# A change to a kernel

A Trainium2 kernel in Tile. Each change is traced through the code before it is run; then its result is given, and at the end why.

## The inputs

From the reference program:

~~~python
kernel_name = 'mk_conv_preact_d2_conv_nchw32_f4a4f8'
def setup_inputs(seed: int = 0):
    np.random.seed(seed)
    _w = jnp.asarray
    def _rec_inputs():
        import jax
        import jax.numpy as jnp
        _gk = jax.random.key(seed)
        x = 0.007807 + 0.1251 * jax.random.normal(jax.random.fold_in(_gk, 1), (32, 32, 128, 128), jnp.float32)
        return x
    x = _rec_inputs()
    def _L0_conv_setup():
        import jax, jax.numpy as jnp
        import numpy as np
        NUM_ITER = 5
        B_S, C, N_C = (32, 32, 128)
        key = jax.random.key(seed)
        X = jax.random.normal(key, (B_S, C, N_C, N_C), dtype=jnp.float32)
        A = jnp.einsum('bcij,bckj->bcik', X, X) / N_C
        A = A + 0.001 * jnp.eye(N_C, dtype=jnp.float32)
        return {'A': A}
    _L0_conv_all = _L0_conv_setup()
    _L0_conv_in = {k: v for k, v in _L0_conv_all.items() if k in ()}
    del _L0_conv_all
    def _L1_conv_setup():
        import jax, jax.numpy as jnp
        import numpy as np
        M1 = 32
        M2 = 32
        key = jax.random.key(seed)
        k1, k2, k3 = jax.random.split(key, 3)
        in_ch, out_ch = (32, 32)
        scale = 1.0 / (in_ch * out_ch)
        x = jax.random.normal(k1, (8, in_ch, 256, 256), dtype=jnp.float32)
        weights1 = scale * jax.random.uniform(k2, (in_ch, out_ch, M1, M2), dtype=jnp.float32)
        weights2 = scale * jax.random.uniform(k3, (in_ch, out_ch, M1, M2), dtype=jnp.float32)
        return {'x': x, 'weights1': weights1, 'weights2': weights2}
    _L1_conv_all = _L1_conv_setup()
    _L1_conv_in = {k: v for k, v in _L1_conv_all.items() if k in ('weights1', 'weights2', )}
    del _L1_conv_all
    return {
        "x": x,
        "L1_conv_weights1": _L1_conv_in["weights1"],
        "L1_conv_weights2": _L1_conv_in["weights2"],
    }
~~~

## The kernel

This version passes the check below. Lines that stand in the diff are not repeated here, as marked.

~~~python
from contextlib import ExitStack
import concourse.bass as bass
import concourse.tile as tile
from concourse import mybir
from concourse.masks import make_identity
from concourse._compat import with_exitstack
F32 = mybir.dt.float32
AF = mybir.ActivationFunctionType
ALU = mybir.AluOpType
AX = mybir.AxisListType
PSUM = bass.MemoryType.PSUM
DRAM = bass.MemoryType.DRAM
P = 128
B = 32
# ... lines 15 to 362 stand in the diff
    n = np.arange(P)
# ... lines 364 to 390 stand in the diff
~~~

## The check

Each version is built for the chip and then run in the instruction-level simulator with its race detector on. The run must end, and the outputs must be finite and agree with the reference within bounds. A version can fail by a data race, a semaphore race, a deadlock, NaN or inf, wrong values, a read of memory that it has not written, or a refusal by the build. The simulator fills memory that was never written with NaN and refuses most reads of bytes that still belong to an earlier tile. Tile gives a tile its slot at its first write; tiles of one tag take their slots in the order in which the code first writes them, while other ready work may be reordered; a deadlock over slots is found when the kernel is built.

## Change 1, to the kernel above

~~~diff
--- before.py
+++ after.py
@@ -15,348 +15,467 @@
 C = 32
 G = 16
 LANES = 4
-NSTEPS = 5
+GROUPS = (26, 6)
+QA = 3 + 12 ** (1 / 3)
+QR = 2 * QA - 9
+QD = 39 / QA
 EPS = 1e-5
-KIN = 16
+K = 64
+KK = 16
 L = 32
-T_FH = slice(0, 128)
-T_FW = slice(128, 192)
-T_IW = slice(192, 448)
-T_IH = slice(448, 576)
+T_FW = slice(0, 64)
+T_FH = slice(64, 192)
+T_IH = slice(192, 448)
+T_IW = slice(448, 576)
 T_COLS = 576
 @with_exitstack
 def conv_preact_kernel(
     ctx: ExitStack,
     tc: tile.TileContext,
     x: bass.AP,
-    w1: bass.AP,
-    w2: bass.AP,
+    xt_in: bass.AP,
+    wk: bass.AP,
     table: bass.AP,
     out: bass.AP,
 ):
     nc = tc.nc
     const = ctx.enter_context(tc.tile_pool(name="const", bufs=1))
     dram = ctx.enter_context(tc.tile_pool(name="dram", bufs=1, space=DRAM))
-    spec = ctx.enter_context(tc.tile_pool(name="spec", bufs=1))
     tab = const.tile([P, T_COLS], F32, name="tab")
     nc.sync.dma_start(out=tab, in_=table)
     ident = const.tile([P, P], F32, name="ident")
     make_identity(nc, ident)
-    eye15 = const.tile([P, 4, P], F32, name="eye15")
-    for j in range(4):
-        nc.vector.tensor_scalar_mul(eye15[:, j, :], ident, 1.5)
+    eyes = {}
+    for name, f in (("eye15", 1.5), ("eye_d", QD), ("eye_q", 36 / 16)):
+        eyes[name] = const.tile([P, 4, P], F32, name=name)
+        for j in range(4):
+            nc.vector.tensor_scalar_mul(eyes[name][:, j, :], ident, f)
     avg_mean = const.tile([P, P], F32, name="avg_mean")
     nc.vector.memset(avg_mean, -1.0 / 512)
     avg_q = const.tile([P, P], F32, name="avg_q")
     nc.vector.memset(avg_q, 1.0 / (P * P))
+    avg_v = const.tile([P, 1], F32, name="avg_v")
+    nc.vector.memset(avg_v, 0.5 / (P * P))
+    avg_0 = const.tile([P, 1], F32, name="avg_0")
+    nc.vector.memset(avg_0, -P * P / 512)
     mid = [dram.tile([P, C, P], F32, name=f"mid{b}", tag=f"mid{b}") for b in range(B)]
-    xs = spec.tile([P, KIN, L, B], F32, name="xs")
-    with ExitStack() as phase:
-        xp = phase.enter_context(tc.tile_pool(name="xp", bufs=3))
-        up = phase.enter_context(tc.tile_pool(name="up", bufs=1))
-        nsp = phase.enter_context(tc.tile_pool(name="nsp", bufs=8))
-        small = phase.enter_context(tc.tile_pool(name="small", bufs=2))
-        ps_ns = phase.enter_context(tc.tile_pool(name="ps_ns", bufs=5, space=PSUM))
-        ps_ax = phase.enter_context(tc.tile_pool(name="ps_ax", bufs=2, space=PSUM))
-        ps_st = phase.enter_context(tc.tile_pool(name="ps_st", bufs=1, space=PSUM))
-        def root(v, n, tag, f=1.0):
-            s0 = small.tile([P, n], F32, tag=f"{tag}_s0", name=f"{tag}_s0")
-            nc.scalar.activation(s0, v, AF.Sqrt, scale=1.0 / (f * f))
-            q = small.tile([P, n], F32, tag=f"{tag}_q", name=f"{tag}_q")
-            nc.vector.reciprocal(q, s0)
-            nc.vector.tensor_mul(q, q, v)
-            nc.vector.scalar_tensor_tensor(q, q, 1.0 / (f * f), s0, ALU.mult, ALU.add)
-            s = small.tile([P, n], F32, tag=f"{tag}_s", name=f"{tag}_s")
-            nc.vector.tensor_scalar_mul(s, q, 0.5 * f)
-            return s
-        def stats(st, tag):
-            f = st.rearrange("p (g c) (e t) -> p g (c e) t", c=2, t=3)
-            ms = small.tile([P, G], F32, tag=f"{tag}_ms", name=f"{tag}_ms")
-            nc.vector.tensor_reduce(ms, f[:, :, :, 1], AX.X, ALU.add)
-            pm = ps_st.tile([P, 64], F32, tag="st", name=f"{tag}_pm")
-            nc.tensor.matmul(pm[:, 0:G], avg_mean, ms, start=True, stop=True)
-            nm = small.tile([P, G], F32, tag=f"{tag}_nm", name=f"{tag}_nm")
-            nc.vector.tensor_copy(nm, pm[:, 0:G])
-            d = small.tile([P, G, 4], F32, tag=f"{tag}_d", name=f"{tag}_d")
-            nc.vector.tensor_tensor(
-                d, f[:, :, :, 1], nm[:, :, None].to_broadcast([P, G, 4]), ALU.add
-            )
-            nc.vector.tensor_mul(d, d, d)
-            nc.vector.scalar_tensor_tensor(
-                d, d, 64.0, f[:, :, :, 2], ALU.mult, ALU.add
-            )
-            q = small.tile([P, C], F32, tag=f"{tag}_qs", name=f"{tag}_qs")
-            nc.vector.tensor_reduce(
-                q, d.rearrange("p g (c e) -> p (g c) e", e=2), AX.X, ALU.add
-            )
-            pq = ps_st.tile([P, 64], F32, tag="st", name=f"{tag}_pq")
-            nc.tensor.matmul(pq[:, 0:C], avg_q, q, start=True, stop=True)
-            return nm, pq[:, 0:C]
-        def prep(b, made):
-            xt = xp.tile([P, C, P], F32, tag="xt", name=f"xt{b}")
-            for i in range(4):
-                nc.sync.dma_start(
-                    out=xt[:, 8 * i : 8 * i + 8, :],
-                    in_=x[b, 8 * i : 8 * i + 8].rearrange("c h w -> h c w"),
-                )
-            yield
-            st = small.tile([P, C, 6], F32, tag="a_st", name=f"a_st{b}")
-            for c in range(C):
-                nc.vector.bn_stats(st[:, c, :], xt[:, c, :])
-                if c % 8 == 7:
+    xs = [dram.tile([KK, P, n, 32], F32, name=f"xs{i}", tag=f"xs{i}") for i, n in enumerate(GROUPS)]
+    od = [
+        dram.tile([n, 2, K, 16, L], F32, name=f"od{i}", tag=f"od{i}") for i, n in enumerate(GROUPS)
+    ]
+    where = [(i, b) for i, n in enumerate(GROUPS) for b in range(n)]
+    sets = ctx.enter_context(tc.tile_pool(name="sets", bufs=1))
+    stp = ctx.enter_context(tc.tile_pool(name="stp", bufs=2))
+    up = ctx.enter_context(tc.tile_pool(name="up", bufs=1))
+    sp = ctx.enter_context(tc.tile_pool(name="sp", bufs=2))
+    small = ctx.enter_context(tc.tile_pool(name="small", bufs=2))
+    modes = ctx.enter_context(tc.tile_pool(name="modes", bufs=1))
+    inv = ctx.enter_context(tc.tile_pool(name="inv", bufs=1))
+    ps_ns = ctx.enter_context(tc.tile_pool(name="ps_ns", bufs=5, space=PSUM))
+    ps_ax = ctx.enter_context(tc.tile_pool(name="ps_ax", bufs=3, space=PSUM))
+    wts = [modes.tile([P, 4, 4, 4, C], F32, name=f"wt{i}") for i in range(2)]
+    xks = [modes.tile([P, B, 32], F32, name=f"xk{i}") for i in range(2)]
+    for t in wts + xks:
+        nc.gpsimd.memset(t, 0.0)
+    def bank(pool=None):
+        if pool is None:
+            pool = ps_ax
+        return pool.tile([P, 4, P], F32, tag="ps", name="ps")
+    def root(v, n, tag, f=1.0):
+        s0 = small.tile([P, n], F32, tag=f"{tag}_s0", name=f"{tag}_s0")
+        nc.scalar.activation(s0, v, AF.Sqrt, scale=1.0 / (f * f))
+        q = small.tile([P, n], F32, tag=f"{tag}_q", name=f"{tag}_q")
+        nc.vector.reciprocal(q, s0)
+        nc.vector.tensor_mul(q, q, v)
+        nc.vector.scalar_tensor_tensor(q, q, 1.0 / (f * f), s0, ALU.mult, ALU.add)
+        s = small.tile([P, n], F32, tag=f"{tag}_s", name=f"{tag}_s")
+        nc.vector.tensor_scalar_mul(s, q, 0.5 * f)
+        return s
+    def moments(st, tag):
+        f = st.rearrange("p (g c) (e t) -> p g (c e) t", c=2, t=3)
+        ms = small.tile([P, G], F32, tag=f"{tag}_ms", name=f"{tag}_ms")
+        nc.vector.tensor_reduce(ms, f[:, :, :, 1], AX.X, ALU.add)
+        pm = bank()[:, 0, 0:G]
+        nc.tensor.matmul(pm, avg_mean, ms, start=True, stop=True)
+        nm = small.tile([P, G], F32, tag=f"{tag}_nm", name=f"{tag}_nm")
+        nc.vector.tensor_copy(nm, pm)
+        d = small.tile([P, G, 4], F32, tag=f"{tag}_d", name=f"{tag}_d")
+        nc.vector.tensor_tensor(
+            d, f[:, :, :, 1], nm[:, :, None].to_broadcast([P, G, 4]), ALU.add
+        )
+        nc.vector.tensor_mul(d, d, d)
+        nc.vector.scalar_tensor_tensor(d, d, 64.0, f[:, :, :, 2], ALU.mult, ALU.add)
+        return ms, nm, d
+    def prep(b, made):
+        st = small.tile([P, C, 6], F32, tag="a_st", name=f"a_st{b}")
+        tiles = []
+        def load(i):
+            t = stp.tile([P, 8, P], F32, tag="xs", name=f"xs{b}_{i}")
+            nc.sync.dma_start(out=t, in_=xt_in[b, :, 8 * i : 8 * i + 8, :])
+            tiles.append(t)
+        load(0)
+        yield
+        for i in range(4):
+            if i < 3:
+                load(i + 1)
+            for c in range(8):
+                nc.vector.bn_stats(st[:, 8 * i + c, :], tiles[i][:, c, :])
+                if c % 4 == 3:
                     yield
-            nm, pq = stats(st, "a")
-            yield
-            v = small.tile([P, C + G], F32, tag="a_v", name=f"a_v{b}")
-            nc.vector.tensor_copy(v[:, 0:C], pq)
-            vg = small.tile([P, G], F32, tag="a_vg", name=f"a_vg{b}")
-            nc.vector.tensor_reduce(
-                vg, v[:, 0:C].rearrange("p (g c) -> p g c", c=2), AX.X, ALU.add
-            )
-            nc.vector.tensor_scalar(v[:, C:], vg, 0.5, EPS, ALU.mult, ALU.add)
-            s = root(v, C + G, "a_r")
-            inv = small.tile([P, C + G], F32, tag="a_inv", name=f"a_inv{b}")
-            nc.vector.reciprocal(inv, s)
-            yield
-            sc = small.tile([P, C], F32, tag="a_sc", name=f"a_sc{b}")
-            nc.vector.tensor_scalar_mul(sc, inv[:, 0:C], 1.0 / P)
-            n = small.tile([P, G, 2], F32, tag="a_n", name=f"a_n{b}")
-            nc.vector.tensor_tensor(
-                n,
-                s[:, 0:C].rearrange("p (g c) -> p g c", c=2),
-                inv[:, C:, None].to_broadcast([P, G, 2]),
+        _, nm, d = moments(st, "a")
+        q = small.tile([P, C], F32, tag="a_qs", name=f"a_qs{b}")
+        nc.vector.tensor_reduce(
+            q, d.rearrange("p g (c e) -> p (g c) e", e=2), AX.X, ALU.add
+        )
+        pq = bank()[:, 0, 0:C]
+        nc.tensor.matmul(pq, avg_q, q, start=True, stop=True)
+        v = small.tile([P, C + G], F32, tag="a_v", name=f"a_v{b}")
+        nc.vector.tensor_copy(v[:, 0:C], pq)
+        yield
+        vg = small.tile([P, G], F32, tag="a_vg", name=f"a_vg{b}")
+        nc.vector.tensor_reduce(
+            vg, v[:, 0:C].rearrange("p (g c) -> p g c", c=2), AX.X, ALU.add
+        )
+        nc.vector.tensor_scalar(v[:, C:], vg, 0.5, EPS, ALU.mult, ALU.add)
+        s = root(v, C + G, "a_r")
+        inv = small.tile([P, C + G], F32, tag="a_inv", name=f"a_inv{b}")
+        nc.vector.reciprocal(inv, s)
+        yield
+        sc = small.tile([P, C], F32, tag="a_sc", name=f"a_sc{b}")
+        nc.vector.tensor_scalar_mul(sc, inv[:, 0:C], 1.0 / P)
+        n = small.tile([P, G, 2], F32, tag="a_n", name=f"a_n{b}")
+        nc.vector.tensor_tensor(
+            n,
+            s[:, 0:C].rearrange("p (g c) -> p g c", c=2),
+            inv[:, C:, None].to_broadcast([P, G, 2]),
+            ALU.mult,
+        )
+        nn = small.tile([P, C], F32, tag="a_nn", name=f"a_nn{b}")
+        nc.vector.tensor_scalar_mul(nn, n.rearrange("p g c -> p (g c)"), float(P))
+        sn = root(nn, C, "a_t")
+        scr = small.tile([P, C], F32, tag="a_scr", name=f"a_scr{b}")
+        nc.vector.tensor_scalar_mul(scr, sc, QR)
+        off = small.tile([P, G, 2], F32, tag="a_off", name=f"a_off{b}")
+        nc.vector.tensor_tensor(
+            off,
+            scr.rearrange("p (g c) -> p g c", c=2),
+            nm[:, :, None].to_broadcast([P, G, 2]),
+            ALU.mult,
+        )
+        made[b] = (nm, sc, sn, scr, off.rearrange("p g c -> p (g c)"))
+        yield
+    def four(tag, bufs):
+        return sets.tile([P, 4, P], F32, tag=tag, name=tag, bufs=bufs)
+    def taken(ps, tag, bufs=4, f=1.0):
+        t = four(tag, bufs)
+        if f == 1.0:
+            nc.scalar.copy(t, ps)
+        else:
+            nc.scalar.mul(t, ps, f)
+        return t
+    def plus(ps, f, t, tag, bufs=4):
+        s = four(tag, bufs)
+        nc.vector.scalar_tensor_tensor(s, ps, f, t, ALU.mult, ALU.add)
+        return s
+    def products(lhsT, rhs):
+        ps = bank(ps_ns)
+        for j in range(4):
+            nc.tensor.matmul(ps[:, j, :], lhsT[:, j, :], rhs[:, j, :], start=True, stop=True)
+        return ps
+    def transposed(t, pool=None):
+        ps = bank(pool)
+        for j in range(4):
+            nc.tensor.transpose(ps[:, j, :], t[:, j, :], ident)
+        return ps
+    raw = {}
+    def fetch(b, g):
+        xt, t = four("xt", 10), four("b", 5)
+        nc.sync.dma_start(out=xt, in_=xt_in[b, :, 4 * g : 4 * g + 4, :])
+        nc.sync.dma_start(out=t, in_=x[b, 4 * g : 4 * g + 4].rearrange("c h w -> h c w"))
+        raw[b, g] = xt, t
+    def staged(b, g, nm, sc, sn, scr, off):
+        chans = range(4 * g, 4 * g + 4)
+        m = four("x", 5)
+        xt, mb = raw.pop((b, g))
+        for j, c in enumerate(chans):
+            nc.gpsimd.tensor_scalar(
+                m[:, j, :],
+                xt[:, j, :],
+                nm[:, c // 2 : c // 2 + 1],
+                sc[:, c : c + 1],
+                ALU.add,
                 ALU.mult,
             )
-            nn = small.tile([P, C], F32, tag="a_nn", name=f"a_nn{b}")
-            nc.vector.tensor_scalar_mul(nn, n.rearrange("p g c -> p (g c)"), float(P))
-            sn = root(nn, C, "a_t")
-            made[b] = (xt, nm, sc, sn)
+            nc.scalar.activation(
+                mb[:, j, :],
+                mb[:, j, :],
+                AF.Identity,
+                bias=off[:, c : c + 1],
+                scale=scr[:, c : c + 1],
+            )
+        r = four("r", 5)
+        nc.gpsimd.tensor_tensor(r, mb, eyes["eye_d"], ALU.add)
+        return xt, m, mb, r
+    def quartic(m, mb, r):
+        v = plus(products(mb, m), -1 / (QA * QR), m, "v")
+        yield
+        w = plus(transposed(v, ps_ns), -QA, r, "w", 3)
+        yield
+        q = plus(products(v, w), -QA / 16, eyes["eye_q"], "q")
+        yield
+        return q
+    def newton(g, sn, xt, m, mb, r):
+        q = yield from quartic(m, mb, r)
+        y = taken(products(q, m), "y")
+        yield
+        m = taken(products(q, y), "m")
+        yield
+        mb = taken(transposed(m, ps_ns), "mb", 2, QR)
+        r = four("r", 5)
+        nc.gpsimd.tensor_tensor(r, mb, eyes["eye_d"], ALU.add)
+        yield
+        q = yield from quartic(m, mb, r)
+        pw, py = products(q, m), products(q, y)
+        w, y = taken(pw, "t", 3), taken(py, "y4", 2)
+        yield
+        t = plus(products(w, q), -0.5, eyes["eye15"], "t", 3)
+        yield
+        ps = products(t, y)
+        for j in range(4):
+            c = 4 * g + j
+            nc.vector.scalar_tensor_tensor(
+                xt[:, j, :], ps[:, j, :], sn[:, c : c + 1], xt[:, j, :], ALU.mult, ALU.add
+            )
+        yield
+    def forward(b, q, u, st, pair):
+        ps = bank()
+        for i, xt in enumerate(pair):
+            nc.tensor.matmul(ps[64 * i : 64 * i + 64], tab[:, T_FW], xt, start=True, stop=True)
+        sw = four("sw", 2)
+        nc.scalar.copy(sw, ps)
+        for i, xt in enumerate(pair):
+            nc.sync.dma_start(out=mid[b][:, 8 * q + 4 * i : 8 * q + 4 * i + 4, :], in_=xt)
+        yield
+        ps = transposed(sw)
+        for i in range(2):
+            c = 8 * q + 4 * i
+            nc.scalar.copy(
+                u[:, :, :, c : c + 4].rearrange("h s l c -> h (s l) c"),
+                ps[:, :, 64 * i : 64 * i + 64].rearrange("h c m -> h m c"),
+            )
+        yield
+        for i, xt in enumerate(pair):
+            for j in range(4):
+                nc.vector.bn_stats(st[:, 8 * q + 4 * i + j, :], xt[:, j, :])
             yield
-        def bank(pool, tag):
-            return pool.tile([P, 4, P], F32, tag=tag, name=tag)
-        def three_less(ps, tag, bufs):
-            t = nsp.tile([P, 4, P], F32, tag=tag, name=tag, bufs=bufs)
-            nc.vector.scalar_tensor_tensor(t, ps, -0.5, eye15, ALU.mult, ALU.add)
-            return t
-        def taken(ps, tag, bufs):
-            t = nsp.tile([P, 4, P], F32, tag=tag, name=tag, bufs=bufs)
-            nc.scalar.copy(t, ps)
-            return t
-        def products(lhsT, rhs):
-            ps = bank(ps_ns, "ns")
+    def spectrum(b, u, st):
+        uv = u.rearrange("h s (t e l) c -> h s e t (l c)", e=2, l=4)
+        ps = bank()
+        for s in range(2):
+            for e in range(2):
+                nc.tensor.matmul(
+                    ps[64 * e : 64 * e + 64],
+                    tab[:, T_FH.start + s * K : T_FH.start + (s + 1) * K],
+                    uv[:, s, e],
+                    start=(s == 0),
+                    stop=(s == 1),
+                )
+        z = four("sw", 2)
+        nc.scalar.copy(z, ps)
+        yield
+        ms, _, d = moments(st, "b")
+        yield
+        q = small.tile([P, G], F32, tag="b_qs", name=f"b_qs{b}")
+        nc.vector.tensor_reduce(q, d, AX.X, ALU.add)
+        qr = small.tile([P, 4, G, 2], F32, tag="b_qr", name=f"b_qr{b}")
+        nc.vector.tensor_copy(qr, q[:, None, :, None].to_broadcast([P, 4, G, 2]))
+        mr = small.tile([P, G, 2], F32, tag="b_mr", name=f"b_mr{b}")
+        nc.vector.tensor_copy(mr, ms[:, :, None].to_broadcast([P, G, 2]))
+        pv = bank()[:, 0, :]
+        nc.tensor.matmul(
+            pv[:, 0:1], qr.rearrange("p l g c -> p (l g c)"), avg_v, start=True, stop=True
+        )
+        nc.tensor.matmul(
+            pv[0:C, 1:2], mr.rearrange("p g c -> p (g c)"), avg_0, start=True, stop=True
+        )
+        v = small.tile([P, 2], F32, tag="b_v", name=f"b_v{b}")
+        nc.vector.tensor_scalar(v[:, 0:1], pv[:, 0:1], 1.0, EPS, ALU.mult, ALU.add)
+        nc.vector.tensor_copy(v[0:C, 1:2], pv[0:C, 1:2])
+        yield
+        s = root(v[:, 0:1], 1, "b_r", 256.0)
+        r = small.tile([P, 1], F32, tag="b_inv", name=f"b_inv{b}")
+        nc.vector.reciprocal(r, s)
+        yield
+        ps = transposed(z)
+        spec = sp.tile([P, KK, 4, 8], F32, tag="spec", name=f"spec{b}")
+        nc.scalar.activation(
+            spec.rearrange("p k q t -> p t q k"),
+            ps.rearrange("p t (e q k) -> p (t e) q k", e=2, q=4),
+            AF.Identity,
+            scale=r,
+        )
+        nc.vector.scalar_tensor_tensor(
+            spec[0:C, 0, 0, 0:1], v[0:C, 1:2], r[0:C], spec[0:C, 0, 0, 0:1], ALU.mult, ALU.add
+        )
+        yield
+        i, j = where[b]
+        nc.sync.dma_start(
+            out=xs[i][:, :, j, :].rearrange("k p m -> p k m"),
+            in_=spec.rearrange("p k q t -> p k (q t)"),
+        )
+        yield
+    def mode_products(i):
+        n = GROUPS[i]
+        def load(step):
+            kk, h = divmod(step, 2)
+            wt = wts[step % 2]
+            for l4 in range(4):
+                rows = slice(32 * l4, 32 * l4 + 32)
+                nc.sync.dma_start(out=wt[rows, l4], in_=wk[kk, h, rows])
+            if not h:
+                nc.sync.dma_start(out=xks[kk % 2][:, 0:n, :], in_=xs[i][kk])
+        load(0)
+        for step in range(2 * KK):
+            yield
+            kk, h = divmod(step, 2)
+            wt, xk = wts[step % 2], xks[kk % 2]
+            if step + 1 < 2 * KK:
+                load(step + 1)
+            if not h:
+                om = modes.tile([P, C, L], F32, tag="om", name=f"om{i}_{kk}", bufs=2)
+            pm = bank()
+            for t in range(4):
+                for q in range(4):
+                    nc.tensor.matmul(
+                        pm[32 * q : 32 * q + 32, t, :],
+                        xk[:, :, 8 * q + 4 * h + t],
+                        wt[:, :, q, t, :],
+                        start=True,
+                        stop=True,
+                    )
+            src = pm.rearrange("p t (l o) -> p o (t l)", l=4)
+            dst = om[:, :, 16 * h : 16 * h + 16]
+            nc.scalar.copy(dst, src)
+            if h:
+                yield
+                for q in range(4):
+                    nc.sync.dma_start(
+                        out=od[i][:, :, KK * q + kk],
+                        in_=om[32 * q : 32 * q + n].rearrange("b (e o) l -> b e o l", e=2),
+                    )
+        yield
+    def inverse(b):
+        g, n = where[b]
+        ob = inv.tile([P, 16, L], F32, tag="ob", name=f"ob{b}", bufs=2)
+        nc.sync.dma_start(out=ob, in_=od[g][n].rearrange("e k o l -> (e k) o l"))
+        yield
+        for d in range(2):
+            pg = [bank() for _ in range(2)]
             for j in range(4):
-                nc.tensor.matmul(
-                    ps[:, j, :], lhsT[:, j, :], rhs[:, j, :], start=True, stop=True
-                )
-            return ps
-        def transposed(t):
-            ps = bank(ps_ns, "ns")
-            for j in range(4):
-                nc.tensor.transpose(ps[:, j, :], t[:, j, :], ident)
-            return ps
-        def newton(g, xt, nm, sc, sn):
-            chans = range(4 * g, 4 * g + 4)
-            y = nsp.tile([P, 4, P], F32, tag="y", name="y0")
-            for j, c in enumerate(chans):
-                nc.gpsimd.tensor_scalar(
-                    y[:, j, :],
-                    xt[:, c, :],
-                    nm[:, c // 2 : c // 2 + 1],
-                    sc[:, c : c + 1],
-                    ALU.add,
-                    ALU.mult,
-                )
-            yield
-            zt = three_less(transposed(y), "zt", 8)
-            yield
-            y = taken(products(zt, y), "y", 8)
-            yield
-            for _ in range(NSTEPS - 2):
-                t = three_less(products(zt, y), "t", 5)
-                yield
-                tt = taken(transposed(t), "tt", 5)
-                yield
-                py, pz = products(tt, y), products(t, zt)
-                y, zt = taken(py, "y", 8), taken(pz, "zt", 8)
-                yield
-            tt = three_less(products(y, zt), "tt", 5)
-            yield
-            ps = products(tt, y)
-            for j, c in enumerate(chans):
-                nc.vector.scalar_tensor_tensor(
-                    xt[:, c, :], ps[:, j, :], sn[:, c : c + 1], xt[:, c, :], ALU.mult, ALU.add
-                )
-            yield
-        def post(b, xt):
-            nc.sync.dma_start(out=mid[b], in_=xt)
-            st = small.tile([P, C, 6], F32, tag="b_st", name=f"b_st{b}")
-            for c in range(C):
-                nc.vector.bn_stats(st[:, c, :], xt[:, c, :])
-                if c % 8 == 7:
-                    yield
-            nm, pq = stats(st, "b")
-            yield
-            vg = small.tile([P, G], F32, tag="b_vg", name=f"b_vg{b}")
-            nc.vector.tensor_reduce(
-                vg, pq.rearrange("p (g c) -> p g c", c=2), AX.X, ALU.add
-            )
-            v = small.tile([P, G], F32, tag="b_v", name=f"b_v{b}")
-            nc.vector.tensor_scalar(v, vg, 0.5, EPS, ALU.mult, ALU.add)
-            s = root(v, G, "b_r", 256.0)
-            r = small.tile([P, G], F32, tag="b_inv", name=f"b_inv{b}")
-            nc.vector.reciprocal(r, s)
-            yield
-            u = up.tile([P, P, C], F32, tag="u", name=f"u{b}")
-            for q in range(C // 4):
-                xn = nsp.tile([P, 4, P], F32, tag="xn", name=f"xn{b}_{q}", bufs=2)
                 for i in range(2):
-                    g = 2 * q + i
-                    nc.gpsimd.tensor_scalar(
-                        xn[:, 2 * i : 2 * i + 2, :],
-                        xt[:, 2 * g : 2 * g + 2, :],
-                        nm[:, g : g + 1],
-                        r[:, g : g + 1],
-                        ALU.add,
-                        ALU.mult,
-                    )
-                yield
-                ps = bank(ps_ax, "ax")
-                for j in range(4):
-                    nc.tensor.matmul(
-                        ps[:, j, :], xn[:, j, :], tab[:, T_FH], start=True, stop=True
-                    )
-                nc.scalar.copy(u[:, :, 4 * q : 4 * q + 4], ps.rearrange("w c m -> w m c"))
-            yield
-            uv = u.rearrange("w (s k r) c -> w s k (r c)", s=2, r=4)
-            ps = ps_ax.tile([P, KIN, L], F32, tag="ax", name=f"f{b}")
-            for kin in range(KIN):
-                for s in range(2):
-                    nc.tensor.matmul(
-                        ps[:, kin, :],
-                        uv[:, s, kin, :],
-                        tab[:, T_FW.start + s * L : T_FW.start + (s + 1) * L],
-                        start=(s == 0),
-                        stop=(s == 1),
-                    )
-                if kin % 4 == 3:
-                    yield
-            nc.vector.tensor_copy(xs[:, :, :, b], ps)
-            yield
-        made = {}
-        back = []
-        for _ in prep(0, made):
-            pass
-        lanes = [None] * LANES
-        left = [C // 4] * B
-        todo = [(b, g) for b in range(B) for g in range(C // 4)]
-        rounds = 0
-        while todo or any(lanes) or back:
-            for i in range(LANES):
-                if lanes[i] is None and todo and rounds >= 3 * i:
-                    b, g = todo.pop(0)
-                    if g == 0:
-                        while b not in made:
-                            if next(back[0], back) is back:
-                                back.pop(0)
-                        if b + 1 < B:
-                            back.append(prep(b + 1, made))
-                    lanes[i] = (b, newton(g, *made[b]))
-                if lanes[i] is not None:
-                    b, steps = lanes[i]
-                    if next(steps, lanes) is lanes:
-                        lanes[i] = None
-                        left[b] -= 1
-                        if not left[b]:
-                            back.append(post(b, made[b][0]))
-            rounds += 1
-            if back and next(back[0], back) is back:
-                back.pop(0)
-    opool = ctx.enter_context(tc.tile_pool(name="opool", bufs=1))
-    ot = opool.tile([P, 8, 4 * KIN, B], F32, name="ot")
-    with ExitStack() as phase:
-        wp = phase.enter_context(tc.tile_pool(name="wp", bufs=2))
-        mp = phase.enter_context(tc.tile_pool(name="mp", bufs=2))
-        ps_m = phase.enter_context(tc.tile_pool(name="ps_m", bufs=1, space=PSUM))
-        ps_t = phase.enter_context(tc.tile_pool(name="ps_t", bufs=3, space=PSUM))
-        for kq in range(4):
-            wt = wp.tile([P, C, 4, L], F32, tag="wt", name=f"wt{kq}")
-            for r in range(4):
-                src = (w1, w2)[r // 2]
-                k0 = (r % 2) * KIN + 4 * kq
-                nc.sync.dma_start(
-                    out=wt[32 * r : 32 * r + 32], in_=src[:, :, k0 : k0 + 4, :]
-                )
-            om = mp.tile([P, 4, 8, 4, L], F32, tag="om", name=f"om{kq}")
-            for lh in range(2):
-                pm = [
-                    ps_m.tile([P, 16, C], F32, tag=f"pm{r}", name=f"pm{kq}_{lh}_{r}")
-                    for r in range(4)
-                ]
-                for k4 in range(4):
-                    for l in range(16):
-                        for r in range(4):
+                    for s in range(2):
+                        for e in range(2):
+                            col = 64 * i + 32 * s
+                            rows = slice(64 * e, 64 * e + 64)
                             nc.tensor.matmul(
-                                pm[r][32 * k4 : 32 * k4 + 32, l, :],
-                                xs[32 * r : 32 * r + 32, 4 * kq + k4, 16 * lh + l, :],
-                                wt[32 * r : 32 * r + 32, :, k4, 16 * lh + l],
+                                pg[e][col : col + 32, j, :],
+                                ob[rows, 8 * d + 4 * i + j, :],
+                                tab[rows, T_IH.start + s * P : T_IH.start + (s + 1) * P],
                                 start=True,
                                 stop=True,
                             )
-                for r in range(4):
-                    src = pm[r].rearrange("p l (o4 og) -> p og o4 l", o4=4)
-                    dst = om[:, r, :, :, 16 * lh : 16 * lh + 16]
-                    if r % 2:
-                        nc.vector.tensor_copy(dst, src)
-                    else:
-                        nc.scalar.copy(dst, src)
-            for r in range(4):
-                omr = om[:, r].rearrange("p og o4 l -> p og (o4 l)")
-                for h in range(2):
-                    pt = ps_t.tile([P, 4, 4, B], F32, tag="pt", name=f"pt{kq}_{r}_{h}")
-                    for i in range(4):
-                        nc.tensor.transpose(pt[:, i].rearrange("p k b -> p (k b)"), omr[:, 4 * h + i, :], ident)
-                    k0 = KIN * r + 4 * kq
-                    dst = ot[:, 4 * h : 4 * h + 4, k0 : k0 + 4, :]
-                    if h:
-                        nc.vector.tensor_copy(dst, pt)
-                    else:
-                        nc.scalar.copy(dst, pt)
-    with ExitStack() as phase:
-        gp = phase.enter_context(tc.tile_pool(name="gp", bufs=8))
-        yp = phase.enter_context(tc.tile_pool(name="yp", bufs=3))
-        ps_g = phase.enter_context(tc.tile_pool(name="ps_g", bufs=1, space=PSUM))
-        ps_y = phase.enter_context(tc.tile_pool(name="ps_y", bufs=4, space=PSUM))
+            gts, yts = [], []
+            for e in range(2):
+                gts.append(inv.tile([P, 4, P], F32, tag="gt", name=f"gt{b}_{d}_{e}", bufs=2))
+                nc.scalar.copy(gts[e], pg[e])
+                for i in range(2):
+                    o = 16 * e + 8 * d + 4 * i
+                    tag, bufs = spare[o // 4 % len(spare)]
+                    y = (sets if tag == "xt" else inv).tile(
+                        [P, 4, P], F32, tag=tag, name=f"yt{b}_{o}", bufs=bufs
+                    )
+                    nc.sync.dma_start(out=y, in_=mid[b][:, o : o + 4, :])
+                    yts.append((o, y))
+            yield
+            for e in range(2):
+                py = [bank() for _ in range(2)]
+                for i in range(2):
+                    rows = slice(64 * i, 64 * i + 64)
+                    nc.tensor.matmul(
+                        py[i], tab[rows, T_IW], gts[e][rows], start=True, stop=True
+                    )
+                for i in range(2):
+                    y = yts[2 * e + i][1]
+                    nc.vector.tensor_add(y, py[i], y)
+                yield
+                for o, y in yts[2 * e : 2 * e + 2]:
+                    nc.sync.dma_start(out=out[b, :, o : o + 4, :], in_=y)
+    made = {}
+    preps = []
+    posts = []
+    backs = []
+    def step(queue):
+        if queue and next(queue[0], queue) is queue:
+            queue.pop(0)
+    spare = [("yt", 7)]
+    lanes = [None] * LANES
+    todo = [(b, g) for b in range(B) for g in range(C // 4)]
+    fetches = list(todo)
+    stages = list(todo)
+    ready = []
+    ended = {}
+    def stage():
+        b, g = stages.pop(0)
+        if g == 0:
+            while b not in made:
+                step(preps)
+            if b + 1 < B:
+                preps.append(prep(b + 1, made))
+        ready.append(staged(b, g, *made[b]))
+        if fetches:
+            fetch(*fetches.pop(0))
+    def end(b, g, xt):
+        if g == 0:
+            u = up.tile([P, 2, L, C], F32, tag="u", name=f"u{b}")
+            st = small.tile([P, C, 6], F32, tag="b_st", name=f"b_st{b}")
+            ended[b] = (u, st, [])
+        u, st, done = ended[b]
+        done.append(xt)
+        if g % 2:
+            posts.append(forward(b, g // 2, u, st, done[-2:]))
+        if g == C // 4 - 1:
+            posts.append(spectrum(b, u, st))
+            i, n = where[b]
+            if n == GROUPS[i] - 1:
+                posts.append(follow(i))
+    def follow(i):
+        backs.append(mode_products(i))
         for b in range(B):
-            xt = yp.tile([P, C, P], F32, tag="xt", name=f"yt{b}")
-            nc.sync.dma_start(out=xt, in_=mid[b])
-            for h in range(2):
-                pg = [
-                    ps_g.tile([P, 4, P], F32, tag=f"pg{q}", name=f"pg{b}_{h}_{q}")
-                    for q in range(4)
-                ]
-                for i in range(4):
-                    for s in range(2):
-                        for o4 in range(4):
-                            rows = slice(32 * o4, 32 * o4 + 32)
-                            nc.tensor.matmul(
-                                pg[o4][64 * s : 64 * s + 64, i, :],
-                                ot[rows, 4 * h + i, :, b],
-                                tab[rows, T_IW.start + s * P : T_IW.start + (s + 1) * P],
-                                start=True,
-                                stop=True,
-                            )
-                for o4 in range(4):
-                    gt = gp.tile([P, 4, P], F32, tag="gt", name=f"gt{b}_{h}_{o4}")
-                    nc.scalar.copy(gt, pg[o4])
-                    py = ps_y.tile([P, 4, P], F32, tag="py", name=f"py{b}_{h}_{o4}")
-                    nc.tensor.matmul(py, tab[:, T_IH], gt, start=True, stop=True)
-                    o = 8 * o4 + 4 * h
-                    nc.vector.tensor_add(xt[:, o : o + 4, :], py, xt[:, o : o + 4, :])
-            for i in range(2):
-                nc.scalar.dma_start(
-                    out=out[b, 16 * i : 16 * i + 16].rearrange("c h w -> h c w"),
-                    in_=xt[:, 16 * i : 16 * i + 16, :],
-                )
+            if where[b][0] == i:
+                backs.append(inverse(b))
+        yield
+    preps.append(prep(0, made))
+    for _ in range(2):
+        fetch(*fetches.pop(0))
+    stage()
+    rounds = 0
+    while todo or any(lanes) or posts or backs:
+        if not todo and not any(lanes):
+            spare = [("yt", 7), ("xt", 10)]
+        for i in range(LANES):
+            if lanes[i] is None and todo and rounds >= 3 * i:
+                b, g = todo.pop(0)
+                xt = ready[0][0]
+                lanes[i] = (b, g, xt, newton(g, made[b][2], *ready.pop(0)))
+                if stages:
+                    stage()
+            if lanes[i] is not None:
+                b, g, xt, steps = lanes[i]
+                if next(steps, lanes) is lanes:
+                    lanes[i] = None
+                    end(b, g, xt)
+            step((backs, preps, backs, posts)[i])
+        rounds += 1
 def _table():
     import numpy as np
     k = np.concatenate([np.arange(32), np.arange(96, 128)])
@@ -364,27 +483,33 @@
     row = 2 * np.pi * (np.outer(n, k) % P) / P
     col = 2 * np.pi * (np.outer(n, np.arange(L)) % P) / P
     t = np.zeros((P, T_COLS))
-    rows = np.stack([np.cos(row), np.sin(row)]).reshape(2, P, 4, KIN)
-    t[:, T_FH] = rows.transpose(1, 0, 3, 2).reshape(P, P)
-    t[:, T_IH] = rows.transpose(0, 2, 3, 1).reshape(P, P)
-    t[:, T_FW] = np.concatenate([np.cos(col), -np.sin(col)], 1)
-    t[:, T_IW] = np.tile(np.concatenate([np.cos(col).T, -np.sin(col).T], 1) / (P * P), (4, 1))
+    t[:, T_FW] = np.concatenate([np.cos(col), np.sin(col)], 1)
+    t[:, T_FH] = np.concatenate([np.cos(row), -np.sin(row)], 1)
+    t[:, T_IH] = np.tile(np.concatenate([np.cos(row).T, np.sin(row).T], 1), (2, 1))
+    t[:, T_IW] = np.tile(np.concatenate([np.cos(col).T, -np.sin(col).T], 0) / (P * P), (2, 1))
     return t.astype(np.float32)
-_INS = ["x", "L1_conv_weights1", "L1_conv_weights2"]
-_OUT = (B, C, P, P)
+_OUT = (B, P, C, P)
 def kernel(**inputs):
     import numpy as np
     import concourse.bacc as bacc
     from concourse.bass_utils import run_bass_kernel_spmd
     nc = bacc.Bacc("TRN2", target_bir_lowering=False, num_devices=1)
-    arrays = {f"in_{n}": np.ascontiguousarray(inputs[n]) for n in _INS}
-    arrays["in_table"] = _table()
-    args = [
-        nc.dram_tensor(n, a.shape, mybir.dt.from_np(a.dtype), kind="ExternalInput").ap()
+    x = np.ascontiguousarray(inputs["x"])
+    w = np.stack([np.asarray(inputs[f"L1_conv_weights{i}"]) for i in (1, 2)])
+    w = w.reshape(2, C, C, 2, KK, 2, 4, 4).transpose(4, 5, 7, 1, 0, 3, 6, 2)
+    arrays = {
+        "in_x": x,
+        "in_xt": np.ascontiguousarray(x.transpose(0, 3, 1, 2)),
+        "in_wk": np.ascontiguousarray(w).reshape(KK, 2, P, 4, 4, C),
+        "in_table": _table(),
+    }
+    aps = {
+        n: nc.dram_tensor(n, a.shape, mybir.dt.from_np(a.dtype), kind="ExternalInput").ap()
         for n, a in arrays.items()
-    ]
+    }
+    args = [aps[f"in_{n}"] for n in ("x", "xt", "wk", "table")]
     args.append(nc.dram_tensor("out", _OUT, F32, kind="ExternalOutput").ap())
     with tile.TileContext(nc) as tc:
         conv_preact_kernel(tc, *args)
     r = run_bass_kernel_spmd(nc, [arrays], core_ids=[0])
-    return r.results[0]["out"]
+    return np.ascontiguousarray(r.results[0]["out"].transpose(0, 2, 3, 1))
~~~

### Trace

1. Hunks in order.
 - Constants: `GROUPS`, `QA`, `QR`, `QD`, `K`, `KK`; the table slices are renamed.
 - Pools: `sets` (tags xt 10, b/x/r 5, v/q/y/m 4, w/t 3, mb/y4/sw 2), `stp`, `up`, `sp`, `small`, `modes`, `inv`; PSUM `ps_ns` 5 and `ps_ax` 3; DRAM `mid`, `xs`, `od`.
 - Generators: `prep`, `quartic`, `newton`, `forward`, `spectrum`, `mode_products`, `inverse`, `follow`.
 - Driver: four lanes, one `step((backs, preps, backs, posts)[i])` per lane visit, and `spare`, which later lends tag xt to `inverse`.
 - Host side: table, weight layout, `in_xt`, output transpose.

2. Space per partition.
 - const: 2304+512+6144+1024+64 = 10048.
 - sets: 53 tiles of 2048 = 108544.
 - stp 8192, up 8192, sp 4096, small about 10688.
 - modes: 16384+8192+8192 = 32768. inv: 4096+4096+14336 = 22528.
 - The sum is about 205056 bytes. The Trainium skill's SBUF page gives about 208 KiB (212992) as usable, so it fits. PSUM is 5+3 = 8 banks of 2 KiB, exactly full.

3. Spectrum layout. `uv` splits l as 8t+4e+l4, and `(t e)` after the transpose gives t8 = 2t+e, so l = 4*t8+l4. The host weights put l4 and the input channel on partitions, then (e,kh) and t, so l = 16h+4t+l4. `xk[:, :, 8 * q + 4 * h + t]` picks the same l. cos·cos plus sin·(-sin) is the real part, as before. The DC term `-P * P / 512` times the sum of four half-row means gives -mean·P². These agree.

4. Unwritten bytes. Are the off-diagonal blocks of `wt` or rows n..31 of `xk` read unwritten? `nc.gpsimd.memset(t, 0.0)` covers both before the loads. For group 1, rows 6..31 of `xk` hold finite old values, and only `om[32 * q : 32 * q + n]` is stored. Closed.

5. PSUM flags. `spectrum` interleaves two accumulation groups, on partitions 0-63 and 64-127 of one bank. By the skill's PSUM page the zero region is bank × written quadrants, so `start=(s == 0)` of one does not touch the other. `pm` and `pv` accumulate nothing. Closed.

6. Lane cadence. `quartic` yields 3 times. `newton` yields 3+1+1+1+3+1+1+1 = 12 and ends on its 13th next. Lane i starts at round 3i and restarts every 13 rounds. Group n (global) starts at 13*(n//4)+3*(n%4) and ends 12 rounds later. Group 1 ends at round 15, group 3 at 21, and group 255 starts at 828 and ends at 840. One batch of 8 groups takes 26 rounds.

7. Posts cadence, one next per round. `forward` has 4 yields, so 5 nexts; `spectrum` has 6 yields, so 7 nexts. A batch costs 4*5+7 = 27 rounds against 26 of arrivals.
 - Batch 0: forwards start at 15, 21, 28, 34; spectrum 39-45.
 - Batch 1 starts at 46, batch n at 46+27(n-1). Batch 25: 694-720, then `follow(0)` at 721-722.
 - Batch 30: F0 831-835, F1 836-840, F2 841-845, F3 846-850, spectrum 851-857. Batch 31 F0 starts at 858.

8. Does this growing backlog alone deadlock tag xt (10 slots)? Fetch of group N needs the forward of group N-10, possibly traced later. Up to there nothing in the `ps_ax` order ahead of that forward depends on a newer xt: `newton` draws only on `ps_ns`, `prep` uses no xt tile, and `inverse` uses yt. The forward can therefore be scheduled while the fetch waits. Closed for rounds up to 840.

9. Backs cadence, two nexts per round from 722. `mode_products(0)` has 32+16+1 = 49 yields, 50 nexts, rounds 722-746. `inverse` has 1+2*3 = 7 yields, 8 nexts, 4 rounds. Inverse n occupies 747+4n onward: inverse 23 is 839-842, inverse 24 is 843-846, inverse 25 is 847-850. So group 0 inverses are still being traced when the lanes empty.

10. At the top of round 841, `if not todo and not any(lanes)` holds, and `spare = [("yt", 7), ("xt", 10)]`. In `inverse`, `spare[o // 4 % len(spare)]` gives xt for odd o//4, which is i = 1. Inverse 23's second half (next 5, round 841) takes xt tiles numbered 256 and 257 (o = 12, 28).
 Slots: xt tiles 0..255 are the groups. After batch 30's F2 frees 244 and 245 for 254 and 255, the ten slots hold 246..255. Tile 256 needs a release among these. The earliest is 246 and 247, by batch 30's F3, first traced at 846; 248 and 249 need batch 31's F0, traced at 858.

11. Is the wait harmless, as in step 8? `ps_ax` is now involved: `nc.tensor.matmul(py[i], ...)` writes its bank without needing y, and only `nc.vector.tensor_add(y, py[i], y)` releases it, which needs the y DMA and so the xt slot. Trace of `ps_ax` first writes:
 - 841: pg, pg, py0 (yt), py1 (needs xt 256, bank held); F2's first bank.
 - 842: py0 (yt), py1 (xt 257, second bank held); F2's transpose bank.
 - 843: inverse 24's pg, pg (they can pass one at a time through the third bank).
 - 844: e=0: py0 (yt), py1 (xt 258, third bank held). e=1: py0 needs a bank.
 - 846: F3 asks for its first bank, `ps = bank()`.

12. Can F3 get a bank? All three are held by adds that wait for xt 256, 257 and 258. Tiles 256 and 257 wait for F3's matmuls, its `mid` stores and its `bn_stats` on 246 and 247. F3's bank is first written after those of round 844 in the same tag, and tag order cannot be changed. 258 waits for a forward later still. The cycle is closed: bank → add → xt slot → F3 → bank. Even if pg allocation stalls earlier, with two banks held, F3 remains behind it.

13. Could a few rounds' shift avoid it? F3 would have to move ahead of round 844, and inverse 24 and 25 would still ask for up to eight more xt tiles before batch 31's F0 at 858, with only two slots freed by F3. Three of those adds hold all banks again, so the finding does not hang on one round.

14. Weighing: layouts, space and initial fills close. The loan of tag xt to `inverse` while six forwards are still untraced makes a slot cycle through the three `ps_ax` banks. It is met when the kernel is built, before any value is computed, so the forecast is a deadlock.

Verdict before the run: it deadlocks (chance of passing: 10 in 100).

### Result

The version deadlocked.

~~~text
DeadlockException: Deadlock detected!
Tile xt_31864 (needed by I-31866, InstDMACopy from kernel.py::193) is waiting for a slot of tag 'xt' (without tag= or offset=, a tile's tag is its name) of pool 'sets' (bufs=10); all of that tag's slots are held by xt_29936, xt_30089, xt_30244, xt_30371, xt_30513, xt_30632, xt_30850, xt_31088, xt_31336, xt_31585.
Tile b_33036 (needed by I-33038, InstDMACopy from kernel.py::194) is waiting for a slot of tag 'b' (without tag= or offset=, a tile's tag is its name) of pool 'sets' (bufs=5); all of that tag's slots are held by b_31865, b_32095, b_32339, b_32532, b_32775.
Tile ob5_34009 (needed by I-34010, InstDMACopy from kernel.py::370) is waiting for a slot of tag 'ob' of pool 'inv' (bufs=2); all of that tag's slots are held by ob3_33391, ob4_33717.
Tile a_nm_33488 (needed by I-33489, InstTensorCopy from kernel.py::101) is waiting for a slot of tag 'a_nm' (without tag= or offset=, a tile's tag is its name) of pool 'small' (bufs=2); all of that tag's slots are held by a_nm_30066, a_nm_31562.
Tile yt4_4_33771 (needed by I-33772, InstDMACopy from kernel.py::397) is waiting for a slot of tag 'yt' of pool 'inv' (bufs=7); all of that tag's slots are held by yt3_12_33591, yt3_16_33446, yt3_20_33448, yt3_24_33595, yt3_28_33597, yt3_8_33589, yt4_0_33769.
If the tiles on a line above must be live at the same time, raise bufs= for their tag or give some of them another tag.
  line 512, in kernel: with tile.TileContext(nc) as tc:
~~~

## Trying a fix

The `xt` line is about `fetch`, not the loan of step 10. Its waiter is group 230, (28,6); the ten holders are 220 to 229. Slots 220 and 221 need batch 27's F2, traced from round 760, lane 3. Lane 1 of that round traces `prep(30)`, whose `a_nm_33488` waits for batch 28's `nm`. That waits for staging of groups 230 and 231, hence for F2. `pq` cannot be written without `nm`, and F2's banks follow `pq` in the `ps_ax` order: the cycle closes. Step 8's count of what precedes a forward misses this. `posts` gets one next per round, 27 against 26 per batch, plus two for `follow(0)`. A repair can bound that backlog; more `a_nm` slots would only postpone it. The loan must also wait for the forwards.

~~~diff
--- before.py
+++ after.py
@@ -461,5 +461,5 @@
     rounds = 0
     while todo or any(lanes) or posts or backs:
-        if not todo and not any(lanes):
+        if not todo and not any(lanes) and not posts:
             spare = [("yt", 7), ("xt", 10)]
         for i in range(LANES):
@@ -476,4 +476,6 @@
                     end(b, g, xt)
             step((backs, preps, backs, posts)[i])
+        if len(posts) > 1:
+            step(posts)
         rounds += 1
 def _table():
~~~

A second next whenever two posts queue keeps F2 of batch b-2 roughly thirty rounds ahead of the `pq` of `prep(b+1)`. `follow(0)` then comes near round 692 and the group 0 inverses end near 822, before the lanes empty. The loan starts only after every forward is traced. No tile is added, so space stays the same. The remaining risk is an ordering or numerical fault that the failed build hid, since no values were computed; it looks modest. Chance of passing: 80 in 100.

The patched version passed the check.

The patched version was built, ran and passed the check, though not on a chip. That bears out the backlog as the cause, and the patch cures the fault for the check. It gives up the one-next-per-round spacing of `posts`, and `inverse` borrows `xt` later. The `not posts` hunk was not tested alone. "would only postpone it" is false for these 32 batches: by the same count, with a third `a_nm` slot that meeting moves to about batch 57, past the last batch. No run tests that slot, or whether the loan of `xt` would then deadlock.

## Why change 1 failed

The rule that decides the case is in the check's own text: tiles of one tag are first written in the order in which the code writes them. A bank of `ps_ax` whose writer cannot run therefore holds back every later bank of that tag, even while other banks are free.

Before the change, `prep` took its banks from `ps_st` and `post` took its transform banks from `ps_ax`, and `xt` held a whole batch in each of three slots. The change put both on one tag and made `xt` a ring of ten group slots.

On a chip. The build stops while the instructions are being ordered, so no program exists and nothing reaches a chip.

On a chip. The build stops while the instructions are being ordered, so no program exists and nothing reaches a chip.

The trace in hindsight. Right outcome by a wrong cause: the build stopped with inverse 5 waiting for its `ob` tile, long before the `spare` loan at round 841. Step 7 supplied the deciding lag, 27 rounds against 26, and recounts correctly. Step 8 is false: "nothing in the `ps_ax` order ahead of that forward depends on a newer xt". Its "Closed for rounds up to 840" fails at 760. Steps 10 to 13 describe a state never reached; no run shows that second cycle by itself. In the patched version the loan waits for `posts` to empty, and the forwards also drain sooner, so its pass does not show that the loan needed the guard. Step 14 blames the loan of `xt` to `inverse`. The `xt` slots and the `ps_ax` order are in the real cycle, but through `prep` and its `a_nm` tile, which step 14 leaves out.

To carry over. When work is split over round-robin queues that share a tag, in PSUM or elsewhere, compute each queue's rounds per batch against arrivals, and follow the writer of each of that tag's tiles through its operand tiles (here `a_nm`) to the slots that their older readers still need.
